# A change to a kernel

A Trainium2 kernel in raw Bass. Each change is traced through the code before it is run; then its result is given, and at the end why.

## The inputs

From the reference program:

~~~python
kernel_name = 'mk_flamingo_gated_d2_seqx_r4_aa1a4b'
~~~

The reference program's inputs, by name, type and shape:

~~~text
x: float32 [8, 112, 256]
ctx_1024: float32 [8, 375, 256]
mask_Bx1xSxS2_ik1: int32 [8, 1, 112, 375]
mask_BxSxS2_bk1: bool [8, 112, 375]
g_xattn: float32 [2]
g_ffn: float32 [2]
L0_xattn_Wq: float32 [256, 256]
L0_xattn_bq: float32 [256]
L0_xattn_Wk: float32 [256, 256]
L0_xattn_bk: float32 [256]
L0_xattn_Wv: float32 [256, 256]
L0_xattn_bv: float32 [256]
L0_xattn_Wo: float32 [256, 256]
L0_ffn_Ws1: float32 [256, 1024]
L0_ffn_bs1: float32 [1024]
L0_ffn_Ws2: float32 [512, 256]
L0_ffn_bs2: float32 [256]
L0_ffn_We1: float32 [12, 256, 1536]
L0_ffn_be1: float32 [12, 1536]
L0_ffn_We2: float32 [12, 768, 256]
L0_ffn_be2: float32 [12, 256]
L0_ffn_Wr: float32 [256, 12]
L0_ffn_br: float32 [12]
L1_xattn_Wq: float32 [256, 256]
L1_xattn_Wk: float32 [256, 256]
L1_xattn_Wv: float32 [256, 256]
L1_xattn_Wo: float32 [256, 256]
L1_ffn_Wp: float32 [256, 256]
L1_ffn_bp: float32 [256]
L1_ffn_We: float32 [8, 256, 256]
L1_ffn_be: float32 [8, 256]
L1_ffn_Vg: float32 [8, 256, 64]
~~~

## The kernel

This version passes the check below. Parts that the changes do not touch are left out, as marked.

~~~python
from contextlib import ExitStack
import concourse.bass as bass
from concourse import mybir
F32 = mybir.dt.float32
F32R = mybir.dt.float32r
BF16 = mybir.dt.bfloat16
I32 = mybir.dt.int32
U32 = mybir.dt.uint32
U8 = mybir.dt.uint8
ALU = mybir.AluOpType
ACT = mybir.ActivationFunctionType
AX = mybir.AxisListType
B = 8
S = 112
D = 256
KD = D // 128
KEYS = 375
KT = 3
KW = KEYS // KT
# ... lines 20 to 34 left out
SLOT = 128
# ... lines 36 to 42 left out
EP = E1 // 2
C_ID = 0
C_TRI = C_ID + 128
C_HEADQ = C_TRI + S
# ... lines 47 to 69 left out
def above(eng, sem, value):
    if not isinstance(value, int) or value > 0:
        eng.wait_ge(sem, value)
# ... lines 73 to 90 left out
    shape = list(a.shape)
    shape[axis] = n
# ... lines 93 to 100 left out
        def sem(name):
            handles.append(stack.enter_context(nc.semaphore(name)))
            return handles[-1]
# ... lines 104 to 113 left out
        def sb(name, shape, dt=F32, stack=ctx):
            return stack.enter_context(nc.sbuf_tensor(name, shape, dt))
# ... lines 116 to 132 left out
        m.bank = [ctx.enter_context(nc.psum_tensor(f"bank{i}", [128, 512], F32)) for i in range(8)]
# ... lines 134 to 184 left out
def project_context(pe, m, b, u, banks):
    pe.wait_ge(m.ctx_in[u], 8 * (b - u) + 16)
    for part in range(4):
        above(pe, m.kv_copied, 4 * (b - 1) + part + 1)
        bank = banks[part]
# ... lines 190 to 211 left out
def normalise_rows(dve, m, row_stat, row_mv, row_dev, row_rstd, rows_done, x_loaded=None):
# ... lines 213 to 222 left out
    for t in range(B):
        dve.tensor_scalar(m.xn[:, t, :], m.x[:, t, :], m.mv[:, t, 0:1], m.rstd[:, t:t + 1],
                          ALU.subtract, ALU.mult).then_inc(rows_done, 1)
# ... lines 226 to 228 left out
def transpose_rows(pe, m, banks, rows_done, turned, turned_copied):
    for t in range(B):
        pe.wait_ge(rows_done, t + 1)
        above(pe, turned_copied, t - 1)
# ... lines 233 to 240 left out
def silu_attention_phase(nc, d, m):
    sem = m.open_phase(nc)
    with ExitStack() as ctx:
        def sb(name, shape, dt=F32):
            return ctx.enter_context(nc.sbuf_tensor(name, shape, dt))
# ... lines 246 to 274 left out
        o_copied, proj_done, x_done = sem("o_copied"), sem("proj_done"), sem("x_done")
        with nc.Block() as block:
# ... lines 277 to 302 left out
            def _(pool):
# ... lines 304 to 309 left out
                def spread_low(b, u):
                    for g in range(NQ):
                        above(pool, score_done, C * (b - 1))
                        q = q2[:, 1, g, b * S:(b + 1) * S] if isinstance(b, int) else q2[:, 1, g, bass.ds(b * S, S)]
                        pool.tensor_tensor(qd[:, u, 1, g, :, :], spread_over(q, 1, HQ),
                                           spread_over(m.const[:, C_HEADQ:C_HEADQ + HQ], 2, S), ALU.mult).then_inc(qdl_done, 1)
# ... lines 316 to 333 left out
            def _(act):
# ... lines 335 to 346 left out
                def high_keys(b, u):
                    for k in range(KD):
                        act.wait_ge(k_done, KD * b + k + 1)
                        for a in range(2):
                            rows = slice(64 * a, 64 * a + 64)
                            ins = act.activation(ks[rows, u, 2 * k + a, :], m.bank[3 + k][rows, 0:KEYS], ACT.Identity, bias=bk[rows, k:k + 1])
                        ins.then_inc(kh_done, 1)
                def spread_high(b, u):
                    above(act, score_done, C * (b - 1))
                    q = q2[:, 0, :, b * S:(b + 1) * S] if isinstance(b, int) else q2[:, 0, :, bass.ds(b * S, S)]
                    for j in range(HQ):
                        ins = act.activation(qd[:, u, 0, :, j, :], q, ACT.Copy, scale=m.const[:, C_HEADQ + j:C_HEADQ + j + 1])
                    ins.then_inc(qdh_done, 1)
# ... lines 360 to 371 left out
                def silu_batch(b, u):
                    for c in range(C):
                        act.wait_ge(score_done, C * b + c + 1)
                        above(act, pv_done, G * b + c // KT - 1)
# ... lines 376 to 382 left out
            def _(dve):
# ... lines 384 to 389 left out
                def copy_values(b, u):
                    for t in range(KT):
                        dve.wait_ge(v_done, 2 * b + t // 2 + 1)
                        ins = dve.tensor_tensor(v[:, u, t, :], m.bank[3 + t // 2][:KW, (t % 2) * D:(t % 2 + 1) * D], bv[:], ALU.add)
                        if t > 0:
                            ins.then_inc(v_copied, 1)
                def mask_chunks(b, u, g):
                    for t in range(KT):
                        slot = attn[:, (g * KT + t) % AR, :, :]
                        dve.wait_ge(silu_done, C * b + g * KT + t + 1)
                        dve.tensor_tensor(slot, slot, spread_over(keep[:, u, t, :], 1, 4), ALU.mult).then_inc(attn_done, 1)
                def low_keys(b, u):
                    for k in range(KD):
                        dve.wait_ge(kh_done, KD * b + k + 1)
                        for a in range(2):
                            rows = slice(64 * a, 64 * a + 64)
                            ins = dve.scalar_tensor_tensor(out=kl[rows, u, k, :], in0=m.bank[3 + k][rows, 0:KEYS], scalar=bk[rows, k:k + 1],
                                                           in1=ks[rows, u, 2 * k + a, :].bitcast(F32), op0=ALU.add, op1=ALU.subtract)
                        ins.then_inc(kl_done, 1)
                dve.wait_ge(bv_in, 16)
                low_keys(0, 0)
                for n in range(2 * NQ):
# ... lines 412 to 415 left out
                    dve.scalar_tensor_tensor(out=q2[:, 1, n % NQ, half], in0=m.bank[n % 3][:, 0:4 * S], scalar=bq[:, n % NQ:n % NQ + 1],
                                             in1=q2[:, 0, n % NQ, half].bitcast(F32), op0=ALU.add, op1=ALU.subtract).then_inc(ql_copied, 1)
                turn_mask(0, 0)
                dve.wait_ge(gates_done, 1)
                def residual(b):
                    dve.wait_ge(proj_done, b + 1)
                    xb = at(m.x, b).rearrange("p a n -> p (a n)")
                    dve.scalar_tensor_tensor(out=xb, in0=m.bank[7][:S, 0:D], scalar=m.gates[:S, 0:1], in1=xb,
                                             op0=ALU.mult, op1=ALU.add).then_inc(x_done, 1)
# ... lines 425 to 443 left out
            def _(pe):
                def project_keys(b, u):
                    pe.wait_ge(ctx_in[u], 8 * (b - u) + 16)
                    for half in range(KD):
                        above(pe, v_copied, 2 * (b - 1) + half + 1)
# ... lines 449 to 467 left out
                for n in range(2 * NQ):
# ... lines 469 to 471 left out
                    above(pe, ql_copied, n - 2)
# ... lines 473 to 480 left out
                def scores(b, u, g):
# ... lines 482 to 485 left out
                    for t in range(KT):
                        c = g * KT + t
                        above(pe, silu_done, C * b + c - 2)
# ... lines 489 to 492 left out
                def values(b, u, g):
                    if g == 0:
                        pe.wait_ge(v_copied, 2 * (b + 1))
                        above(pe, o_copied, b - 1)
# ... lines 497 to 503 left out
                def project_out(b, u):
                    pe.wait_ge(o_copied, b + 1)
                    above(pe, x_done, b)
                    for g in range(G):
                        mm = pe.matmul(m.bank[7][:S, 0:D], oT[:, u, g, :], wo[:, g, :], start=g == 0, stop=g == G - 1)
                    mm.then_inc(proj_done, 1)
# ... lines 510 to 530 left out
def route_phase(nc, d, m):
    sem = m.open_phase(nc)
    wr, br, ws1, bs1, ws2, bs2, ys, wts, pos, xg_d = m.wr, m.br, m.ws1, m.bs1, m.ws2, m.bs2, m.ys, m.wts, m.pos, m.xg_d
    with ExitStack() as ctx:
        def sb(name, shape, dt=F32):
            return ctx.enter_context(nc.sbuf_tensor(name, shape, dt))
# ... lines 537 to 560 left out
        with nc.Block() as block:
# ... lines 562 to 584 left out
            def _(act):
# ... lines 586 to 591 left out
                for n in range(2 * SM):
                    act.wait_ge(h_done, n + 1)
                    above(act, act_done, n - 1)
# ... lines 595 to 598 left out
            def _(dve):
                count = [0]
                def then(ins):
                    ins.then_inc(step, 1)
# ... lines 603 to 609 left out
                then(dve.tensor_tensor(logit[:], m.bank[7][:S, 0:B * E0].rearrange("p (t e) -> p t e", t=B),
                                       spread_over(br[:], 1, B), ALU.add))
                then(dve.tensor_scalar(logit[:], logit[:], 1.0 / TAU, None, ALU.mult))
                for t in range(B):
                    ins = dve.max(top[:, t, :], logit[:, t, :])
                then(ins)
                dve.tensor_tensor(gap[:], top[:, :, 1], top[:, :, 0], ALU.subtract).then_inc(gap_done, 1)
                for t in range(B):
                    ins = dve.max_index(topi[:, t, :], top[:, t, :], logit[:, t, :])
                then(ins)
# ... lines 620 to 623 left out
                dve.tensor_tensor(both[:], hot[:, 0, :, :], hot[:, 1, :, :], ALU.add).then_inc(both_done, 1)
                dve.wait_ge(ex_done, 1)
                then(dve.tensor_scalar(den[:], ex[:], 1.0, None, ALU.add))
                then(dve.reciprocal(wts[:, 0, :], den[:]))
                then(dve.tensor_tensor(wts[:, 1, :], ex[:], wts[:, 0, :], ALU.mult))
                dve.wait_ge(count_done, 1)
                for t in range(B):
                    then(dve.tensor_tensor(run[:, t + 1, :], m.bank[6][:, t * E0:(t + 1) * E0], run[:, t, :], ALU.add))
                then(dve.tensor_tensor(over[:], spread_over(run[:, B, :], 2, THR),
                                       spread_over(m.const[:, C_THR:C_THR + THR], 1, E0), ALU.is_gt))
                then(dve.tensor_reduce(tiles[:], over[:], AX.X, ALU.add))
                then(dve.tensor_scalar(tiles[:], tiles[:], 1.0, None, ALU.max))
                then(dve.tensor_tensor(low[:], spread_over(tiles[:], 1, E0),
                                       m.const[:, C_LOW:C_LOW + E0 * E0].rearrange("p (a b) -> p a b", a=E0), ALU.mult))
                then(dve.tensor_reduce(start[:], low[:], AX.X, ALU.add))
                then(dve.tensor_tensor(end[:], start[:], tiles[:], ALU.add))
                then(dve.tensor_tensor(base[:], m.bank[7][:S, 128:128 + B * E0].rearrange("p (t e) -> p t e", t=B),
                                       run[:S, 0:B, :], ALU.add))
                then(dve.scalar_tensor_tensor(out=base[:], in0=spread_over(start[:S, :], 1, B), scalar=float(SLOT), in1=base[:],
                                              op0=ALU.mult, op1=ALU.add))
                then(dve.tensor_tensor(picked[:], hot[:], spread_over(base[:], 1, 2), ALU.mult))
                then(dve.tensor_reduce(posf[:], picked[:], AX.X, ALU.add))
# ... lines 646 to 648 left out
                then(dve.tensor_scalar(m.first_tile[:, E0 + 1:E0 + 2], end[0:1, E0 - 1:E0], -1.0, float(ET + 1), ALU.mult, ALU.add))
                then(dve.scalar_tensor_tensor(out=three[:], in0=start[0:1, 1::2], scalar=float(1 << TB), in1=start[0:1, 0::2], op0=ALU.mult, op1=ALU.add))
                then(dve.scalar_tensor_tensor(out=three[:], in0=end[0:1, 1::2], scalar=float(1 << 2 * TB), in1=three[:], op0=ALU.mult, op1=ALU.add))
                then(dve.tensor_copy(m.first_tiles[:], three[:]))
                for n in range(2 * SM):
                    dve.wait_ge(gelu_done, n + 1)
                    dve.scalar_tensor_tensor(out=act_s[:, n % SM, (n // SM) * 4 * S:(n // SM + 1) * 4 * S],
                                             in0=m.bank[2 + 2 * (n % 2)][:, 0:4 * S], scalar=bs1[:, n % SM:n % SM + 1],
                                             in1=gel[:, n % 2, :], op0=ALU.add, op1=ALU.mult).then_inc(act_done, 1)
                for t in range(B):
                    dve.wait_ge(y_done, t + 1)
                    dve.tensor_tensor(ys[:, t, :], m.bank[t % 2][:S, 0:D], bs2[:], ALU.add).then_inc(y_copied, 1)
            @block.tensor
            def _(pe):
# ... lines 663 to 671 left out
                def hidden(n):
                    above(pe, act_done, n - 1)
# ... lines 674 to 688 left out
                for t in range(B):
                    above(pe, y_copied, t - 1)
# ... lines 691 to 700 left out
def turn_slots(pe, m, j):
    pe.wait_ge(m.rows_in, 16 * j + 16)
    above(pe, m.turned_copied, j)
# ... lines 704 to 710 left out
def expert_phase(nc, d, m):
    sem = m.open_phase(nc)
    with ExitStack() as ctx:
        def sb(name, shape, dt=F32):
            return ctx.enter_context(nc.sbuf_tensor(name, shape, dt))
# ... lines 716 to 723 left out
        def experts(eng, expert, tile, after=None):
# ... lines 725 to 736 left out
        with nc.Block() as block:
# ... lines 738 to 757 left out
            def _(act):
                def gelus(j, u):
                    for c in range(C):
                        act.wait_ge(h_done, C * j + c + 1)
                        act.wait_ge(act_done, C * j + c + 1)
                        for i in range(2):
                            ins = act.activation(gel[:, c, i, :], m.bank[c][:, (2 + i) * SLOT:(3 + i) * SLOT], ACT.Gelu,
                                                 bias=m.b1[:, u, HM + 2 * c + i:HM + 2 * c + i + 1])
                        ins.then_inc(gelu_done, 1)
# ... lines 767 to 772 left out
            def _(dve):
                dve.sem_inc(act_done, C)
                dve.sem_inc(y_copied, 1)
                def multiply(j, u):
                    for c in range(C):
                        dve.wait_ge(gelu_done, C * j + c + 1)
                        dve.wait_ge(y_done, j + 1)
                        for i in range(2):
                            ins = dve.scalar_tensor_tensor(out=act_e[:, 2 * c + i, :], in0=m.bank[c][:, i * SLOT:(i + 1) * SLOT],
                                                           scalar=m.b1[:, u, 2 * c + i:2 * c + i + 1], in1=gel[:, c, i, :],
                                                           op0=ALU.add, op1=ALU.mult)
                        ins.then_inc(act_done, 1)
                    dve.wait_ge(y_done, j + 2)
                    dve.wait_ge(y_out, 16 * j + 16)
                    dve.tensor_tensor(y[:], m.bank[4][:, 0:D], m.b2[:, u, :], ALU.add).then_inc(y_copied, 1)
# ... lines 788 to 816 left out
def soft_attention_phase(nc, d, m):
    sem = m.open_phase(nc)
    with ExitStack() as ctx:
        def sb(name, shape, dt=F32):
            return ctx.enter_context(nc.sbuf_tensor(name, shape, dt))
# ... lines 822 to 852 left out
        o_copied, proj_done, x_done = sem("o_copied1"), sem("proj_done1"), sem("x_done1")
# ... lines 854 to 863 left out
        first = [flat[1][:, q * 4 * S:(q + 1) * 4 * S] for q in range(EP)]
# ... lines 865 to 882 left out
        with nc.Block() as block:
            @block.sync
            def _(sp):
# ... lines 886 to 904 left out
                sp.wait_ge(vd_zero, EP)
# ... lines 906 to 910 left out
            def _(pool):
# ... lines 912 to 923 left out
                def spread_low(b, u):
                    for g in range(NQ):
                        above(pool, score_done, H * (b - 1))
                        q = q2[:, 1, g, b * S:(b + 1) * S] if isinstance(b, int) else q2[:, 1, g, bass.ds(b * S, S)]
                        pool.tensor_tensor(qd[:, u, 1, g, :, :], spread_over(q, 1, HQ),
                                           spread_over(m.const[:, C_HEADQ:C_HEADQ + HQ], 2, S), ALU.mult).then_inc(qdl_done, 1)
# ... lines 930 to 939 left out
                for q in range(EP):
                    pool.memset(m.vd[q], 0.0).then_inc(vd_zero, 1)
            @block.scalar
            def _(act):
# ... lines 944 to 968 left out
                def copy_probs(n, slot, bank):
                    act.wait_ge(pT_done, n + 1)
                    above(act, pv_done, n - PR + 1)
                    act.activation(pT[:, slot, :, :], m.bank[bank][:KW, 0:KT * S].rearrange("p (t n) -> p t n", t=KT),
                                   ACT.Copy).then_inc(pTa_copied, 1)
                def batch(b, u):
                    for h in range(H):
                        n = H * b + h
                        act.wait_ge(max_done, n + 1)
                        above(act, pT_done, n - PR + 1)
                        act.activation(p[:, h % PR, :], sm[:, h % PR, :], ACT.Exp, bias=least[:, h % PR:h % PR + 1],
                                       scale=-1.0, accum_out=rsum[:, u, h:h + 1]).then_inc(exp_done, 1)
# ... lines 981 to 999 left out
                for half in range(2):
# ... lines 1001 to 1004 left out
                    for q in range(EP):
                        n = half * EP + q
# ... lines 1007 to 1011 left out
            def _(dve):
                for t in range(B):
                    dve.wait_ge(got[t], 32)
                    dve.scalar_tensor_tensor(out=m.ys[:, t, :], in0=yg[:, 0, t, :], scalar=m.wts[:, 0, t:t + 1], in1=m.ys[:, t, :],
                                             op0=ALU.mult, op1=ALU.add).then_inc(added, 1)
                    dve.wait_ge(added, 2 * t + 1)
                    dve.scalar_tensor_tensor(out=m.ys[:, t, :], in0=yg[:, 1, t, :], scalar=m.wts[:, 1, t:t + 1], in1=m.ys[:, t, :],
                                             op0=ALU.mult, op1=ALU.add).then_inc(added, 1)
                    dve.wait_ge(added, 2 * t + 2)
                    dve.scalar_tensor_tensor(out=m.x[:, t, :], in0=m.ys[:, t, :], scalar=m.gates[:S, 2:3], in1=m.x[:, t, :],
                                             op0=ALU.mult, op1=ALU.add).then_inc(ready, 16 // B)
# ... lines 1023 to 1031 left out
                def turn_mask(b, u):
                    dve.wait_ge(mask_in[u], 8 * (b - u) + 16)
                    dve.tensor_scalar(bias[:, u, :], maskr[:, u, :], 0.0, NEG1, ALU.is_gt, ALU.mult).then_inc(bias_done, 1)
                def maximum(b, u, h):
                    n = H * b + h
                    above(dve, exp_done, n - PR + 1)
                    hold(dve, score_done, n + 1, m.passed)
                    dve.tensor_tensor_reduce(sm[:, h % PR, :], m.bank[(H * u + h) % 3][:S, 0:KEYS], bias[:, u, :], -SCALE, FAR,
                                             ALU.add, ALU.min, least[:, h % PR:h % PR + 1]).then_inc(max_done, 1)
                def copy_probs(n, slot, bank):
                    dve.wait_ge(pT_done, n + 1)
                    above(dve, pv_done, n - PR + 1)
# ... lines 1044 to 1050 left out
                def divide(b, u):
                    dve.wait_ge(rb_done, b + 1)
                    dve.wait_ge(o_copied, b + 1)
                    dve.tensor_tensor(oT[:, u, :, :], m.bank[7][:, 0:G * S].rearrange("p (g n) -> p g n", g=G), oT[:, u, :, :],
                                      ALU.mult).then_inc(norm_done, 1)
                def residual(b, u):
                    dve.wait_ge(proj_done, b + 1)
                    xb = at(m.x, b).rearrange("p a n -> p (a n)")
                    dve.scalar_tensor_tensor(out=xb, in0=m.bank[7][:S, 0:D], scalar=m.gates[:S, 1:2], in1=xb,
                                             op0=ALU.mult, op1=ALU.add).then_inc(x_done, 1)
# ... lines 1061 to 1092 left out
                def half_rows(half):
# ... lines 1094 to 1097 left out
                    for t in range(HB * half, HB * (half + 1)):
                        dve.tensor_scalar(m.xn[:, t, :], m.x[:, t, :], m.mv[:, t, 0:1], m.rstd[:, t:t + 1],
                                          ALU.subtract, ALU.mult).then_inc(rows2, 1)
# ... lines 1101 to 1107 left out
            def _(pe):
# ... lines 1109 to 1114 left out
                def project_queries(half):
                    for g in range(NQ):
                        n = half * NQ + g
                        above(pe, ql_copied, n - 2)
# ... lines 1119 to 1129 left out
                def scores(b, u, h):
# ... lines 1131 to 1134 left out
                    above(pe, max_done, H * b + h - (1 if u == 0 and h < 2 else 2))
# ... lines 1136 to 1143 left out
                        mm = pe.transpose(m.bank[4 + h % 2][:KW, t * S:(t + 1) * S], p[:, h % PR, t * KW:(t + 1) * KW], m.ident[:S, :S])
                    mm.then_inc(pT_done, 1)
                def values(b, u, h):
                    if h == 0:
                        pe.wait_ge(v_in[u], 8 * (b - u) + 16)
                        above(pe, o_copied, b - 1)
                    wait_probs_copied(pe, b, h)
                    g, j = h // 4, h % 4
                    for t in range(KT):
                        mm = pe.matmul(ovbank[u][32 * j:32 * j + DH, g * S:(g + 1) * S], v[:, u, t, h * DH:(h + 1) * DH],
                                       pT[:, h % PR, t, :], start=t == 0, stop=t == KT - 1, tile_position=(0, 32 * j))
                    mm.then_inc(pv_done, 1)
                def turn_sums(b, u):
                    pe.wait_ge(rinv_done, b + 1)
                    above(pe, x_done, b)
                    pe.transpose(m.bank[7][:H, 0:S], rinv[:, u, :], m.ident[:S, :S]).then_inc(rT_done, 1)
                def spread_sums(b, u):
                    pe.wait_ge(rT_copied, b + 1)
                    for g in range(G):
                        mm = pe.matmul(m.bank[7][:, g * S:(g + 1) * S], m.const[:H, C_SPREAD + g * 128:C_SPREAD + (g + 1) * 128],
                                       rT[:, u, :], start=True, stop=True)
                    mm.then_inc(rb_done, 1)
                def project_out(b, u, half):
                    if half == 0:
                        pe.wait_ge(norm_done, b + 1)
                    for g in range(half * G // 2, (half + 1) * G // 2):
                        mm = pe.matmul(m.bank[7][:S, 0:D], oT[:, u, g, :], m.wo1[:, g, :], start=g == 0, stop=g == G - 1)
                    if half == 1:
                        mm.then_inc(proj_done, 1)
                def batch(b, u):
                    first = known(b, 0)
                    for h in range(H):
                        scores(b, u, h)
                        if h >= TL or not first:
                            turn_probs(b if h >= TL else b - 1, (h - TL) % H)
                        if h >= VL:
                            values(b, u, h - VL)
                        elif not first:
                            values(b - 1, 1 - u, H + h - VL)
                        if not first:
                            if h == 3:
                                turn_sums(b - 1, 1 - u)
                            if h == 5:
                                spread_sums(b - 1, 1 - u)
                            for i in range(2):
                                if h == PROJECT[i]:
                                    project_out(b - 1, 1 - u, i)
                pairs(pe, batch)
                for h in range(VL):
                    if h < TL:
                        turn_probs(B - 1, H - TL + h)
                    values(B - 1, 1, H - VL + h)
                turn_sums(B - 1, 1)
                spread_sums(B - 1, 1)
                for half in range(2):
                    project_out(B - 1, 1, half)
                for half in range(2):
                    for t in range(HB * half, HB * (half + 1)):
                        pe.wait_ge(rows2, t + 1)
                        above(pe, turned2_copied, t - 1)
                        for k in range(KD):
                            mm = pe.transpose(m.bank[t % 2][:, k * S:(k + 1) * S], m.xn[:, t, k * 128:(k + 1) * 128], m.ident[:S, :S])
                        mm.then_inc(turned2, 1)
                    pe.wait_ge(turned2_copied, HB * (half + 1))
                    if half == 0:
                        pe.wait_ge(vg_in, 16)
                    for q in range(EP):
                        n = half * EP + q
                        above(pe, xe_copied, n - 1)
                        for k in range(KD):
                            mm = pe.matmul(m.bank[2 + n % 2][:, 0:4 * S], m.vg[:, k, q * 128:(q + 1) * 128],
                                           m.xT[:, k, half * 4 * S:(half + 1) * 4 * S], start=k == 0, stop=k == KD - 1)
                        mm.then_inc(xe_done, 1)
    m.close_phase()
def gated_phase(nc, d, m):
    sem = m.open_phase(nc)
    with ExitStack() as ctx:
        def sb(name, shape, dt=F32):
            return ctx.enter_context(nc.sbuf_tensor(name, shape, dt))
        we, wp = sb("we", [128, KD, E1 * D]), sb("wp", [128, KD, D])
        weh, wel = sb("weh", [128, KD, E1 * D], F32R), sb("wel", [128, KD, E1 * D], F32R)
# ... lines 1225 to 1231 stand in the diff
        top, topi, topf = sb("top1", [S, B, 8]), sb("topi1", [S, B, 8], U32), sb("topf1", [S, B, 2])
        hot = sb("hot1", [S, 2, B, E1])
        over, overb, onesb = sb("over1", [S, B, E1]), sb("overb", [S, B, E1], BF16), sb("ones1", [S, S], BF16)
        cnt, some, none = sb("cnt", [S, 1]), sb("some", [S, 1]), sb("none", [S, 1])
        mask, fw, sw, swz = sb("chosen1", [S, B, E1]), sb("fw", [S, B, E1]), sb("sw", [S, B]), sb("swz", [S, B])
        w9, w9T = sb("w9", [S, B, E1 + 1]), sb("w9T", [E1 + 1, B, S])
# ... lines 1238 to 1250 stand in the diff
            @block.sync
            def _(sp):
                sp.dma_start(we[:], d["WeT"].rearrange("(k p) n -> p k n", p=128)).then_inc(we_in, 16)
                sp.dma_start(wp[:], d["WpT"].rearrange("(k p) n -> p k n", p=128)).then_inc(wp_in, 16)
                sp.dma_start(bb[0:E1, :], d["L1_ffn_be"]).then_inc(wp_in, 16)
                sp.dma_start(bb[E1:E1 + 1, :], d["L1_ffn_bp"].partition_broadcast(1)).then_inc(wp_in, 16)
                for t in range(B):
                    sp.wait_ge(tile_done, t + 1)
                    sp.dma_start(d["out"][t], m.x[:, t, :]).then_inc(out_done[t % 2], 16)
                for u in range(2):
                    sp.wait_ge(out_done[u], 16 * B // 2)
            @block.gpsimd
            def _(pool):
                for k in range(KD):
                    pool.tensor_copy(xTh[:, k, :], m.xT[:, k, :]).then_inc(high_done, 1)
                pool.wait_ge(we_in, 16)
                for n in range(2 * EP):
# ... lines 1268 to 1280 stand in the diff
                act.wait_ge(wT_done, 1)
                act.activation(w9T[:, 0:4, :], m.bank[0][:E1 + 1, 0:4 * S].rearrange("p (t n) -> p t n", t=4), ACT.Copy).then_inc(wT_copied, 1)
                act.activation(w9T[:, 4:8, :], m.bank[1][:E1 + 1, 0:4 * S].rearrange("p (t n) -> p t n", t=4), ACT.Copy).then_inc(wT_copied, 1)
                for t in range(B):
                    act.wait_ge(base_done, t + 1)
                    above(act, tile_done, t - 1)
                    act.activation(acc[:, t % 2, :], m.bank[3 - t % 2][:S, 0:D], ACT.Copy).then_inc(base_copied, 1)
            @block.vector
            def _(dve):
                count = [0]
                def then(ins):
                    ins.then_inc(step, 1)
                    count[0] += 1
                    dve.wait_ge(step, count[0])
                dve.memset(onesb[:], 1.0).then_inc(over_done, 1)
                dve.memset(w9[:], 1.0).then_inc(over_done, 1)
                LOW = (7, 10) + tuple(range(14, 14 + 4 * EP, 2))
                def low(i):
                    dve.wait_ge(high_done, i + 1)
                    n = i - KD
# ... lines 1301 to 1311 stand in the diff
                then(dve.tensor_reduce(rmin[:], res[:], AX.X, ALU.min))
                dve.tensor_tensor(gap[:], res[:], spread_over(rmin[:], 2, E1), ALU.subtract).then_inc(gap_done, 1)
                dve.wait_ge(ex_done, 1)
                then(dve.tensor_reduce(rsum[:], ex[:], AX.X, ALU.add))
                then(dve.reciprocal(rinv[:], rsum[:]))
                then(dve.tensor_tensor(rw[:], ex[:], spread_over(rinv[:], 2, E1), ALU.mult))
                then(dve.tensor_scalar(over[:], rw[:], 1.0 / E1, None, ALU.is_gt))
                dve.tensor_copy(overb[:], over[:]).then_inc(over_done, 1)
                for t in range(B):
                    ins = dve.max(top[:, t, :], rw[:, t, :])
                then(ins)
                for t in range(B):
                    ins = dve.max_index(topi[:, t, :], top[:, t, :], rw[:, t, :])
                then(ins)
                then(dve.tensor_copy(topf[:], topi[:, :, 0:2]))
                for c in range(2):
                    then(dve.tensor_tensor(hot[:, c, :, :], spread_over(m.const[:S, C_IOTA:C_IOTA + E1], 1, B),
                                           spread_over(topf[:, :, c], 2, E1), ALU.is_equal))
                dve.wait_ge(cnt_done, 1)
                then(dve.tensor_reduce(cnt[:], m.bank[2][:S, 0:B * E1], AX.X, ALU.max))
                then(dve.tensor_scalar(some[:], cnt[:], 0.0, None, ALU.is_gt))
                then(dve.tensor_scalar(none[:], cnt[:], 0.0, None, ALU.is_equal))
                then(dve.tensor_scalar(mask[:], over[:], some[:, 0:1], None, ALU.mult))
                then(dve.scalar_tensor_tensor(out=mask[:], in0=hot[:, 0, :, :], scalar=none[:, 0:1], in1=mask[:],
                                              op0=ALU.mult, op1=ALU.add))
                then(dve.tensor_tensor(fw[:], rw[:], mask[:], ALU.mult))
                then(dve.tensor_tensor(mask[:], hot[:, 0, :, :], hot[:, 1, :, :], ALU.add))
                then(dve.tensor_tensor(fw[:], fw[:], mask[:], ALU.mult))
                then(dve.tensor_reduce(sw[:], fw[:], AX.X, ALU.add))
                then(dve.tensor_scalar(swz[:], sw[:], 0.0, None, ALU.is_equal))
                then(dve.tensor_tensor(sw[:], sw[:], swz[:], ALU.add))
                then(dve.reciprocal(rinv[:], sw[:]))
                dve.tensor_tensor(w9[:, :, 0:E1], fw[:], spread_over(rinv[:], 2, E1), ALU.mult).then_inc(w_done, 1)
                dve.wait_ge(w_done, 1)
                n = 0
                for t in range(B):
                    dve.wait_ge(base_copied, t + 1)
                    for q in range(EP):
                        dve.wait_ge(e_done, EP * t + q + 1)
                        for a in range(2):
                            e = 2 * q + a
                            ins = dve.scalar_tensor_tensor(out=acc[:, t % 2, :], in0=m.bank[4 + q][:S, a * D:(a + 1) * D],
                                                           scalar=w9[:, t, e:e + 1], in1=acc[:, t % 2, :], op0=ALU.mult, op1=ALU.add)
                            ins.then_inc(e_added, 1)
                            n += 1
                            dve.wait_ge(e_added, n)
                    dve.scalar_tensor_tensor(out=m.x[:, t, :], in0=acc[:, t % 2, :], scalar=m.gates[:S, 3:4], in1=m.x[:, t, :],
                                             op0=ALU.mult, op1=ALU.add).then_inc(tile_done, 1)
            @block.tensor
            def _(pe):
                for n in range(B * EP):
                    above(pe, diff_done, n - 3)
                    pe.matmul(m.bank[4 + n % 4][:S, :], m.xe[n // EP // 4][n % EP][:, (n // EP % 4) * S:(n // EP % 4 + 1) * S], m.vd[n % EP],
                              start=True, stop=True).then_inc(proj_done, 1)
                def experts(t, pairs_of_experts=range(EP)):
                    for q in pairs_of_experts:
                        above(pe, e_added, 2 * (EP * (t - 1) + q + 1))
                        n = 0
                        for xs, ws in ((xTh, weh), (xTh, wel), (xTl, weh)):
                            for k in range(KD):
                                mm = pe.matmul(m.bank[4 + q][:S, :], xs[:, k, t * S:(t + 1) * S], ws[:, k, q * 2 * D:(q + 1) * 2 * D],
                                               start=n == 0, stop=n == 3 * KD - 1)
                                n += 1
                        mm.then_inc(e_done, 1)
                pe.wait_ge(low_done, 2 * EP + KD)
                pe.wait_ge(diff_done, B * EP)
                experts(0, range(0, EP // 2 + 1))
                pe.wait_ge(over_done, 3)
                pe.matmul(m.bank[2][:S, 0:B * E1], onesb[:], overb[:].rearrange("p t e -> p (t e)"), start=True, stop=True).then_inc(cnt_done, 1)
                experts(0, range(EP // 2 + 1, EP))
                def pretrained(t):
                    for k in range(KD):
                        pe.matmul(m.bank[3 - t % 2][:S, 0:D], m.xT[:, k, t * S:(t + 1) * S], wp[:, k, :], start=k == 0, stop=False)
                pe.wait_ge(wp_in, 48)
                pretrained(0)
                pe.wait_ge(w_done, 1)
                for t in range(B):
                    mm = pe.transpose(m.bank[t // 4][:E1 + 1, (t % 4) * S:(t % 4 + 1) * S], w9[:, t, :], m.ident[:S, :S])
                mm.then_inc(wT_done, 1)
                pretrained(1)
                pe.wait_ge(wT_copied, 2)
                for t in range(B):
                    above(pe, base_copied, t - 1)
# ... lines 1395 to 1439 left out
~~~

## The check

Each version is built for the chip and then run in the instruction-level simulator with its race detector on. The run must end, and the outputs must be finite and agree with the reference within bounds. A version can fail by a data race, a semaphore race, a deadlock, NaN or inf, wrong values, a read of memory that it has not written, or a refusal by the build. The simulator fills memory that was never written with NaN and refuses most reads of bytes that still belong to an earlier tile.

## Change 1, to the kernel above

~~~diff
--- before.py
+++ after.py
@@ -1225,7 +1225,8 @@
         xTh, xTl = sb("xTh", [128, KD, B * S], F32R), sb("xTl", [128, KD, B * S], F32R)
         bb = sb("bb", [E1 + 1, D])
         diff = sb("diff", [S, 2, 2, D])
-        junk = sb("junk", [S, 2, D])
+        JR = 4
+        junk, junk_v = sb("junk", [S, JR, D]), sb("junk_v", [S, 2, D])
         r2, res = sb("r2", [S, B, E1]), sb("res", [S, B, E1])
         rmin, rsum, rinv = sb("rmin", [S, B]), sb("rsum", [S, B]), sb("rinv", [S, B])
         gap, ex, rw = sb("gap1", [S, B, E1]), sb("ex1", [S, B, E1]), sb("rw", [S, B, E1])
@@ -1238,13 +1239,17 @@
         acc = sb("acc", [S, 2, D])
         wp_in, we_in = sem("wp_in"), sem("we_in")
         high_done, low_done = sem("high_done"), sem("low_done")
-        proj_done, diff_done, sq_done = sem("gproj_done"), sem("diff_done"), sem("sq_done")
+        proj_done, diff_done, sq_done, sqv_done = sem("gproj_done"), sem("diff_done"), sem("sq_done"), sem("sqv_done")
         gap_done, ex_done, over_done, cnt_done, w_done, wT_done, wT_copied = (sem(n) for n in
             ("ggap_done", "gex_done", "over_done", "cnt_done", "w_done", "wT_done", "wT_copied"))
         base_done, base_copied, e_done, e_added, tile_done = (sem(n) for n in
             ("base_done", "base_copied", "e_done", "e_added", "tile_done"))
         step, res_done = sem("gate_step"), sem("res_done")
         out_done = [sem("out_done0"), sem("out_done1")]
+        def on_act(n):
+            return (0,) if n % 2 == 0 else (0, 1)
+        def squares_to(n):
+            return sum(len(on_act(i)) for i in range(n + 1))
         def part(n):
             return slice((n % EP) * (E1 * D // EP), (n % EP + 1) * (E1 * D // EP))
         with nc.Block() as block:
@@ -1268,13 +1273,16 @@
                     pool.tensor_copy(weh[:, n // EP, part(n)], we[:, n // EP, part(n)]).then_inc(high_done, 1)
             @block.scalar
             def _(act):
+                c = 0
                 for n in range(B * EP):
                     act.wait_ge(diff_done, n + 1)
-                    for a in range(2):
-                        ins = act.activation(junk[:, a, :], diff[:, n % 2, a, :], ACT.Square,
-                                             accum_out=r2[:, n // EP, 2 * (n % EP) + a:2 * (n % EP) + a + 1])
-                        ins.then_inc(sq_done, 1)
-                        act.wait_ge(sq_done, 2 * n + a + 1)
+                    for a in on_act(n):
+                        above(act, sq_done, c - JR + 1)
+                        act.activation(junk[:, c % JR, :], diff[:, n % 2, a, :], ACT.Square,
+                                       accum_out=r2[:, n // EP, 2 * (n % EP) + a:2 * (n % EP) + a + 1]).then_inc(sq_done, 1)
+                        c += 1
+                act.wait_ge(sq_done, c)
+                act.wait_ge(sqv_done, B * EP // 2)
                 act.activation(res[:], r2[:], ACT.Sqrt).then_inc(res_done, 1)
                 act.wait_ge(gap_done, 1)
                 act.activation(ex[:], gap[:], ACT.Exp, scale=-1.0).then_inc(ex_done, 1)
@@ -1301,11 +1309,19 @@
                     w, h, l = ((m.xT[:, i, :], xTh[:, i, :], xTl[:, i, :]) if i < KD else
                                (we[:, n // EP, part(n)], weh[:, n // EP, part(n)], wel[:, n // EP, part(n)]))
                     dve.tensor_tensor(l, w, h.bitcast(F32), ALU.subtract).then_inc(low_done, 1)
+                def square(n):
+                    above(dve, sqv_done, n // 2 - 1)
+                    dve.tensor_tensor_reduce(junk_v[:, n // 2 % 2, :], diff[:, n % 2, 1, :], diff[:, n % 2, 1, :], 1.0, 0.0, ALU.mult, ALU.add,
+                                             r2[:, n // EP, 2 * (n % EP) + 1:2 * (n % EP) + 2]).then_inc(sqv_done, 1)
                 for n in range(B * EP):
                     dve.wait_ge(proj_done, n + 1)
-                    above(dve, sq_done, 2 * (n - 1))
+                    if n > 1:
+                        dve.wait_ge(sq_done, squares_to(n - 2))
                     dve.tensor_tensor(diff[:, n % 2, :, :], m.bank[4 + n % 4][:S, :].rearrange("p (a n) -> p a n", a=2),
                                       spread_over(m.xn[:, n // EP, :], 1, 2), ALU.subtract).then_inc(diff_done, 1)
+                    if n % 2 == 1:
+                        dve.wait_ge(diff_done, n)
+                        square(n - 1)
                     if n in LOW:
                         low(LOW.index(n))
                 dve.wait_ge(res_done, 1)
~~~

### Trace

1. The diff, hunk by hunk.
   - Buffers: `junk` goes from [S, 2, D] to [S, 4, D], and `junk_v` [S, 2, D] is new.
   - Semaphores and helpers: `sqv_done`, `on_act(n)` and `squares_to(n)` are new.
   - Scalar queue: the square loop walks `on_act(n)` with a running `c`. It waits on an older square instead of the one just issued, and takes two waits before `Sqrt`.
   - Vector queue: `square(n)` is new. The wait before each `diff` write changes, and `square(n - 1)` is issued at odd n.

2. Are all columns of `r2` still produced? `on_act` gives (0,) at even n and (0, 1) at odd n. Vector runs `square(n - 1)` at n = 1, 3, ..., hence squares 0, 2, 4, ... with a = 1. The loop length is B*EP = 8*EP, which is even, so the last odd n, 8*EP-1, issues square 8*EP-2. The Vector target `r2[:, n // EP, 2 * (n % EP) + 1:2 * (n % EP) + 2]` is the a = 1 column. Every column is written exactly once, and the two engines never share bytes.

3. Does the new Vector instruction compute the same thing? The printed `maximum` has the argument order out, in0, in1, scale, initial value, op0, op1, accumulator. There `-SCALE` multiplies the sum and `FAR` starts the minimum. Here 1.0 scales `diff*diff`, 0.0 starts the addition, and `ALU.mult, ALU.add` gives the sum of squares. All operands are fp32 in SBUF on S = 112 partitions from the tensors' start. Both inputs are one access pattern, so they share a start quadrant, and the different-quadrant hang does not arise. The rounding order differs slightly from Scalar's, at fp32 level only.

4. Scalar's `junk` ring. `above(act, sq_done, c - JR + 1)` with JR = 4:
   - c = 0..3 gives -3..0, no wait, slots 0..3.
   - c = 4 waits for 1, so square 0, the last writer of slot 0, has landed.
   - c = 17 waits for 14, and squares 0..13 include 13, the last user of slot 1.
   
   No two writes to one slot are outstanding together. Accumulator outputs go to separate columns, so dropping the wait after each square leaves no dependent read.

5. Vector's `junk_v` ring. `above(dve, sqv_done, n // 2 - 1)`: n = 0 gives -1 and n = 2 gives 0, so there is no wait on slots 0 and 1. n = 4 waits for 1, which is square 0 of slot 0. n = 6 waits for 2, which is square 2 of slot 1. The distance is right.

6. Does `square` read a `diff` still being written by its own engine? The Trainium skill's page on VectorE says the DRAIN does not make a same-engine read-after-write safe, so a wait is needed. At n = 1, diffs 0 and 1 have been issued, and `dve.wait_ge(diff_done, n)` waits for 1, the landing of diff 0. `square(0)` reads slot 0. At n = 17 the wait is 17, so diffs 0..16 have landed and `square(16)` reads slot 0. Diff 17 may be in flight, but it is in slot 1. The read is ordered.

7. May `diff` n overwrite slot n%2 while Scalar reads diff n-2? `squares_to(n - 2)` sums Scalar's squares through index n-2:
   - n = 2 waits for 1 (diff 0, a = 0).
   - n = 3 waits for 3 (both halves of diff 1 included).
   - n = 4 waits for 4.
   - n = 5 waits for 6.
   
   Scalar counts 1, 2, 1, 2, ..., so the totals are 1, 3, 4, 6 and match. For n = 0 and 1 nothing precedes, and `if n > 1` skips the wait. Scalar's strict FIFO, with one engine incrementing `sq_done`, means no other increment can satisfy the count early.

8. The remaining reader of the slot is Vector's own square. At n = 2, `diff[:, 0, :, :]` is rewritten, while `square(0)` read `diff[:, 0, 1, :]` one instruction earlier, at the end of iteration 1. The wait on `sq_done` says nothing about `sqv_done`, and the wait inside `square` is too old. Is this a race? It is a write after a read on one queue. The skill says VectorE is strict FIFO, and describes the next operation as starting after the previous one's last input is consumed, with a drain following. The hazards it measures as unsafe are reads that follow writes, where data sits in the pipe. Here the earlier instruction consumes its inputs before the later one streams its first output. The same page notes that an instruction that is not held may start earlier, so this is not full completion. The square's reads still go ahead of the later writes through the one in-order datapath. At n = 4, 6, ..., 8*EP-2 the pattern is identical, sometimes with `low` between. How strictly the detector treats this case is not shown by a printed line, so a residual chance of a reported race remains.

9. `Sqrt` reads `r2`. `act.wait_ge(sq_done, c)` uses the final c, 4*EP*3 = 12*EP, which is all Scalar squares. `act.wait_ge(sqv_done, B * EP // 2)` is 4*EP, which equals the number of Vector squares from step 2. Both accumulator producers are covered. Each increment is attached to the producing instruction, the same form that `maximum` uses for `least`, later read by Scalar through `max_done`.

10. Can the engines wait in a ring? Vector at n needs Scalar through n-2; Scalar n-2 needs `diff_done` n-1, already issued by Vector at iteration n-2. `square(n-1)` waits for the earlier diff on its own queue, already issued. Tensor waits for `diff_done` n-3, unaffected in count. `low` waits for GpSimd copies, whose printed producers need `m.xT` and `we`, not any square. Scalar finishes after the last diff and last square, and Vector's `dve.wait_ge(res_done, 1)` comes after both are issued. No cycle appears.

11. Tensor writes `m.bank[4 + n % 4]` after diff n-4 landed, since `above(pe, diff_done, n - 3)` is unchanged. The new square touches no PSUM, so no bank collision is added.

12. Space and names. `junk` grows by 2*256*4 = 2048 bytes and `junk_v` adds 2048, so 4 KiB per partition. The total cannot be formed from the printed lines. One more semaphore comes from `sem(...)`, which appends to `handles` like its neighbours. `c` in the Scalar function is a local integer, and `JR` is defined before use.

13. Weighing. All cross-engine reads, writes and counts close with exact numbers. The riskiest access is the rewrite of `diff[:, n % 2, :, :]` at even n behind Vector's own `square(n - 2)`. It rests on in-order consumption on that queue, while `dve.wait_ge(sq_done, squares_to(n - 2))` closes Scalar's side. The risks left are a detector stricter than that and the unseen space total. The forecast is a pass.

Verdict before the run: it passes the check (chance of passing: 82 in 100).

### Result

The version failed with a data race.

~~~text
RaceCondition: Single-core race (core 0)
WRITE(diff) without proper synchronization with prior op READ(diff) which is DVE instruction #935, but this WRITE is only synchronized with DVE instructions through #933.
Prior Instruction I-7429 : DVE TENSOR_TENSOR_REDUCE wait:S[diff_done]>=1 out=[dt.float32@junk_v_set:[[512, 112], [1, 256]], dt.float32@r2_set+1:[[64, 112], [1, 1]]] in=[dt.float32@diff_set+256:[[1024, 112], [1, 256]], dt.float32@diff_set+256:[[1024, 112], [1, 256]], 0, 1] isa_opcode=174 verify=True op_name=TENSOR_TENSOR_REDUCE rd1_en=True subdim=0 shape=CustomDveShape.TTSS imm2=0.0 row=2 perf_max=0 stateful=False 
Current Instruction I-7432 : DVE TensorTensor wait:S[sq_done]>=1 out=[dt.float32@diff_set:[[1024, 112], [1, 512]]] in=[dt.float32@bank6_set:[[512, 112], [1, 512]], dt.float32@xn_set:[[2048, 112], [0, 2], [1, 256]]] op=AluOpType.subtract  update:S[diff_done]++1
~~~

## Trying a fix

Step 8 named this pair: READ(diff) #935 is `square(0)`, I-7429; the WRITE, I-7432, is diff 2, holding only `sq_done` >= 1 and synchronized through #933. Queue order does not suffice. Before diff n, `sqv_done` must reach n // 2; odd n needs nothing new.

~~~diff
--- before.py
+++ after.py
@@ -1318,4 +1318,6 @@
                     if n > 1:
                         dve.wait_ge(sq_done, squares_to(n - 2))
+                    if n % 2 == 0:
+                        above(dve, sqv_done, n // 2)
                     dve.tensor_tensor(diff[:, n % 2, :, :], m.bank[4 + n % 4][:S, :].rearrange("p (a n) -> p a n", a=2),
                                       spread_over(m.xn[:, n // EP, :], 1, 2), ALU.subtract).then_inc(diff_done, 1)
~~~

Before diff 2 the wait is for 1, `square(0)`; before diff 4 it is for 2, `square(2)`. Each counted square was issued one iteration earlier on the same queue, so no deadlock arises. Later increments follow the wait, and no memory is added. `junk`, `junk_v`, and the waits before `Sqrt` recount correctly. The remaining risk is a second fault hidden by this one, likely small since the `maximum` form already passes. Chance of passing: 90 in 100.

The patched version passed the check.

The pass confirms that waiting for `sqv_done` before an even diff removes the reported race; the patched version was not run on a chip. It cures the fault, giving up only the overlap of a square with the next rewrite of its slot. Two wordings need correction. "holding only": the loop also waits on `proj_done`. "Each counted square was issued one iteration earlier": that holds for the newest; at n = 4, `square(0)` is older.

## Why change 1 failed

The rule comes from the message: the checker wants a completion wait even for a write after a read on one Vector queue. Before the change both squares ran on Scalar, and `above(dve, sq_done, 2 * (n - 1))` covered every reader of the slot.

Chip harm is unclear: the stale results that the Trainium skill's VectorE page measures are reads after writes, and the page also says that an instruction not held starts earlier.

The trace in hindsight. Step 8 went wrong. It found the exact pair, noted that "The wait on `sq_done` says nothing about `sqv_done`", and then let in-order consumption on the queue close it. Strict FIFO order is issue order. The measured failures it cites are reads after writes, and the absence of a measured failure for the reverse order was taken as safety.

The printed code pointed the other way. In the same phase `then` waits after each step, including between the `fw` step that reads `mask` and the next instruction, which rewrites `mask` on Vector.

Step 7 is sound in its totals 1, 3, 4, 6, but covers Scalar alone. Step 13 repeated step 8's assumption and set a pass above it. The other counts, including 12\*EP and 4\*EP in step 9, recount correctly, and the patched version passed with them unchanged.

To carry over: when part of a buffer's readers moves to the engine that also rewrites it, check that a wait or an explicit drain before the rewrite covers the moved readers' completion too; this checker does not take Vector queue order as ordering a write after a read.
